# A change to a kernel

A Trainium2 kernel in Tile. Each change is traced through the code before it is run; then its result is given, and at the end why.

## The inputs

From the reference program:

~~~python
kernel_name = 'mk_prb_d1_jaxref_r4_e43d69'
_drawn_inputs = setup_inputs
def setup_inputs(seed: int=0):
    np.random.seed(seed)
    _w = jnp.asarray
    def _L0_attn_setup():
        import jax, jax.numpy as jnp
        import numpy as np
        import math
        D_MODEL = 256
        NUM_HEADS = 16
        D_HEAD = D_MODEL // NUM_HEADS
        N_FREQ = D_HEAD // 2 + 1
        COMPRESSION_RATIO = 0.5
        def _spectral_filter(t, mask):
            tf = jnp.fft.rfft(t, axis=-1)
            tf = tf * mask
            return jnp.fft.irfft(tf, n=t.shape[-1], axis=-1).astype(t.dtype)
        key = jax.random.key(seed)
        k_x, k_qkv, k_out, k_b, k_m = jax.random.split(key, 5)
        B, S = (2, 512)
        x = jax.random.normal(k_x, (B, S, D_MODEL), dtype=jnp.float32)
        w_qkv = jax.random.normal(k_qkv, (D_MODEL, 3 * D_MODEL), dtype=jnp.float32) / math.sqrt(D_MODEL)
        w_out = jax.random.normal(k_out, (D_MODEL, D_MODEL), dtype=jnp.float32) / math.sqrt(D_MODEL)
        b_out = jax.random.normal(k_b, (D_MODEL,), dtype=jnp.float32) * 0.01
        init_logit = math.log(COMPRESSION_RATIO / (1.0 - COMPRESSION_RATIO))
        mask_logits = init_logit + 0.1 * jax.random.normal(k_m, (N_FREQ,), dtype=jnp.float32)
        return {'x': x, 'w_qkv': w_qkv, 'w_out': w_out, 'b_out': b_out, 'mask_logits': mask_logits}
    _L0_attn_in = _L0_attn_setup()
    def _L0_ffn_setup():
        import jax, jax.numpy as jnp
        import numpy as np
        import math
        BETA = 0.9
        THRESHOLD = 1.0
        NUM_STEPS = 5
        ALPHA = 2.0
        @jax.custom_vjp
        def spike_fn(u):
            return (u > 0).astype(u.dtype)
        def _spike_fwd(u):
            return (spike_fn(u), u)
        def _spike_bwd(u, g):
            s = jnp.pi / 2.0 * ALPHA * u
            return (g * (ALPHA / 2.0) / (1.0 + s * s),)
        spike_fn.defvjp(_spike_fwd, _spike_bwd)
        key = jax.random.key(seed)
        k1, k2, k3 = jax.random.split(key, 3)
        n_embd = 256
        x = jax.random.normal(k1, (4, 512, n_embd), dtype=jnp.float32)
        W_fc = jax.random.normal(k2, (4 * n_embd, n_embd), dtype=jnp.float32) / math.sqrt(n_embd)
        W_proj = jax.random.normal(k3, (n_embd, 4 * n_embd), dtype=jnp.float32) / math.sqrt(4 * n_embd)
        return {'x': x, 'W_fc': W_fc, 'W_proj': W_proj}
    _L0_ffn_in = _L0_ffn_setup()
    _d = {'L0_attn_x': _L0_attn_in['x'], 'L0_attn_w_qkv': _L0_attn_in['w_qkv'], 'L0_attn_w_out': _L0_attn_in['w_out'], 'L0_attn_b_out': _L0_attn_in['b_out'], 'L0_attn_mask_logits': _L0_attn_in['mask_logits'], 'L0_ffn_W_fc': _L0_ffn_in['W_fc'], 'L0_ffn_W_proj': _L0_ffn_in['W_proj']}
    _x0 = _d['L0_attn_x']
    _d['L0_attn_x'] = jax.random.normal(jax.random.fold_in(jax.random.key(seed), 1), (2, 2048, 256), dtype=_x0.dtype)
    del _x0
    return _d
def setup_inputs(seed=0):
    import zlib
    import numpy as np
    out = dict(_drawn_inputs(seed))
    spreads = {}
    factors = {'L0_attn_b_out': 7.009, 'L0_attn_mask_logits': 35.705}
    for name, (base, spread) in spreads.items():
        noise = np.random.default_rng([zlib.crc32(name.encode()), seed]).standard_normal(out[name].shape)
        drawn = base * np.exp(spread * noise) if base else spread * noise
        out[name] = jnp.asarray(drawn.astype(out[name].dtype))
    for name, factor in factors.items():
        out[name] = (out[name] * factor).astype(out[name].dtype)
    return out
~~~

## The kernel

This version passes the check below.

~~~python
import math
from collections import deque
from contextlib import ExitStack, contextmanager, nullcontext
import numpy as np
import concourse.bass as bass
import concourse.tile as tile
from concourse import mybir
from concourse.bass import ds
from concourse.masks import make_identity
from concourse._compat import with_exitstack
F32 = mybir.dt.float32
FR = mybir.dt.float32r
I32 = mybir.dt.int32
AF = mybir.ActivationFunctionType
ALU = mybir.AluOpType
AX = mybir.AxisListType
B, S, D = 2, 2048, 256
H, DH = 16, 16
FF = 1024
P = 128
CH = 512
NCHB = S // CH
KT = S // P
NPR = H // 2
HS = S // 2
VW = 3 * DH
BETA, NSTEP = 0.9, 5
EPS = 1e-5
RATE = 0.385
@with_exitstack
def block_kernel(ctx: ExitStack, tc: tile.TileContext, x, w_qkv, w_out, b_out, mask_logits, w_fc, w_proj, basis, out):
    nc = tc.nc
    PSUM = bass.MemoryType.PSUM
    xf = x.rearrange("b s d -> (b s) d")
    of = out.rearrange("b s d -> (b s) d")
    qd = tc.dram_tile([B, H, 2, DH, S], F32, name="qd")
    kd = tc.dram_tile([B, H, 2, DH, S], F32, name="kd")
    nd = tc.dram_tile([B, H, 2, S], F32, name="nd")
    vd = tc.dram_tile([B, NPR, P, KT * 2 * DH], F32, name="vd")
    xd = tc.dram_tile([B * NCHB, P, 2 * CH], F32, name="xd")
    based = tc.dram_tile([B * S, D], F32, name="based")
    const = ctx.enter_context(tc.tile_pool(name="const", bufs=1))
    ps_s = ctx.enter_context(tc.tile_pool(name="ps_s", bufs=3, space=PSUM))
    ps_a = ctx.enter_context(tc.tile_pool(name="ps_a", bufs=1, space=PSUM))
    ps_f = ctx.enter_context(tc.tile_pool(name="ps_f", bufs=1, space=PSUM))
    def slot(name):
        return ps_s.tile([P, 2, 512], F32, tag="s", name=name)
    def f32(ap):
        return ap.bitcast(F32)
    def copy(eng, dst, src):
        (nc.scalar.copy if eng is nc.scalar else eng.tensor_copy)(dst, src)
    def split(hi, lo, src, eng):
        copy(eng, hi, src)
        nc.vector.tensor_tensor(lo, src, f32(hi), ALU.subtract)
    def mm3(o, ah, al, bh, bl, first, last):
        nc.tensor.matmul(o, al, bh, start=first, stop=False)
        nc.tensor.matmul(o, ah, bl, start=False, stop=False)
        nc.tensor.matmul(o, ah, bh, start=False, stop=last)
    halves = []
    def bank_pro(name):
        if not halves:
            t = slot(name)
            halves.extend([t[:, 1, :], t[:, 0, :]])
        return halves.pop()
    def bank_fill(name):
        return ps_f.tile([P, 512], F32, tag="f", name=name)
    wq_h = const.tile([P, 2, 3 * D], FR, tag="wq_h", name="wq_h")
    wq_l = const.tile([P, 2, 3 * D], FR, tag="wq_l", name="wq_l")
    wo_h = const.tile([P, 2, D], FR, tag="wo_h", name="wo_h")
    wo_l = const.tile([P, 2, D], FR, tag="wo_l", name="wo_l")
    fc_h = const.tile([P, 2, FF], FR, tag="fc_h", name="fc_h")
    fc_l = const.tile([P, 2, FF], FR, tag="fc_l", name="fc_l")
    pj_h = const.tile([P, 8, D], FR, tag="pj_h", name="pj_h")
    pj_l = const.tile([P, 8, D], FR, tag="pj_l", name="pj_l")
    bo = const.tile([P, D], F32, tag="bo", name="bo")
    smx = const.tile([P, 8], F32, tag="smx", name="smx")
    smn = const.tile([P, 8], F32, tag="smn", name="smn")
    nhalf = const.tile([P, 4], F32, tag="nhalf", name="nhalf")
    hones = const.tile([P, 2, H], FR, tag="hones", name="hones")
    kss = [const.tile([P, S], FR, tag=f"ks_{i}", name=f"ks_{i}") for i in range(2)]
    vps = [const.tile([P, KT * VW + DH], F32, tag=f"vp_{i}", name=f"vp_{i}") for i in range(2)]
    ident = const.tile([P, P], F32, tag="ident", name="ident")
    kmx = {}
    def load_x(c, wk, queue):
        t = wk.tile([P, 4, D], F32, tag="x", name=f"x_{c}")
        queue.dma_start(t, xf[c * CH:(c + 1) * CH, :].rearrange("(j p) d -> p j d", p=P))
        return t
    def project(c, xt, bank, ev, wk):
        b, cb = divmod(c, NCHB)
        cols = slice(cb * CH, (cb + 1) * CH)
        st = wk.tile([P, 4, 6], F32, tag="st", name=f"st_{c}")
        mv = wk.tile([P, 4, 2], F32, tag="mv", name=f"mv_{c}")
        for j in range(4):
            nc.vector.bn_stats(st[:, j, :], xt[:, j, :])
            nc.vector.bn_aggr(mv[:, j, :], st[:, j, :])
        ve = wk.tile([P, 4], F32, tag="ve", name=f"ve_{c}")
        nc.vector.tensor_scalar_add(ve, mv[:, :, 1], EPS)
        rs = wk.tile([P, 4], F32, tag="rs", name=f"rs_{c}")
        nc.gpsimd.tensor_tensor(rs, ve, nhalf, ALU.pow)
        t2 = wk.tile([P, 4], F32, tag="t2", name=f"t2_{c}")
        nc.vector.tensor_mul(t2, rs, rs)
        nc.vector.tensor_mul(t2, t2, ve)
        nc.vector.tensor_scalar(t2, t2, -0.5, 1.5, ALU.mult, ALU.add)
        nc.vector.tensor_mul(rs, rs, t2)
        xn = wk.tile([P, 4, D], F32, tag="xn", name=f"xn_{c}")
        for j in range(4):
            nc.vector.tensor_scalar(xn[:, j, :], xt[:, j, :], mv[:, j, 0:1], rs[:, j:j + 1], ALU.subtract, ALU.mult)
        yield
        xh = wk.tile([P, 2, CH], FR, tag="xh", name=f"xh_{c}")
        xl = wk.tile([P, 2, CH], FR, tag="xl", name=f"xl_{c}")
        for o in range(2):
            t = bank(f"xt_{c}_{o}")
            for j in range(4):
                nc.tensor.transpose(t[:, j * P:(j + 1) * P], xn[:, j, o * P:(o + 1) * P], ident)
            copy(ev, xt[:, 2 * o:2 * o + 2, :], t.rearrange("p (j d) -> p j d", j=2))
            nc.vector.tensor_copy(xh[:, o, :], xt[:, 2 * o:2 * o + 2, :].rearrange("p j d -> p (j d)"))
            nc.vector.tensor_tensor(xl[:, o, :], xt[:, 2 * o:2 * o + 2, :].rearrange("p j d -> p (j d)"), f32(xh[:, o, :]), ALU.subtract)
            yield
        nc.sync.dma_start(xd[c], xt.rearrange("p j d -> p (j d)"))
        sqs = []
        for w in range(2):
            for g in range(2):
                col = w * D + g * P
                t = bank(f"qk_{c}_{w}_{g}")
                for o in range(2):
                    mm3(t, wq_h[:, o, col:col + P], wq_l[:, o, col:col + P], xh[:, o, :], xl[:, o, :], o == 0, o == 1)
                th = wk.tile([P, CH], FR, tag="qh", name=f"qh_{c}_{w}_{g}")
                tl = wk.tile([P, CH], FR, tag="ql", name=f"ql_{c}_{w}_{g}")
                split(th, tl, t, ev)
                dst = (qd, kd)[w]
                for n, part in enumerate((th, tl)):
                    nc.sync.dma_start(dst[b, 8 * g:8 * g + 8, n, :, cols], f32(part))
                sq = wk.tile([P, CH], FR, tag=f"sq{2 * w + g}", name=f"sq_{c}_{w}_{g}")
                nc.gpsimd.tensor_tensor(sq, f32(th), f32(th), ALU.mult)
                sqs.append(sq)
                yield
        vst = wk.tile([P, NPR, 4, 2 * DH], F32, tag="vst", name=f"vst_{c}")
        for u in range(2):
            t = bank(f"v_{c}_{u}").rearrange("p (j d) -> p j d", j=2)
            for j in range(2):
                r = (2 * u + j) * P
                for o in range(2):
                    mm3(t[:, j, :], xh[:, o, r:r + P], xl[:, o, r:r + P], wq_h[:, o, 2 * D:], wq_l[:, o, 2 * D:], o == 0, o == 1)
                copy(ev, vst[:, :, 2 * u + j, :], t[:, j, :].rearrange("p (r e) -> p r e", e=2 * DH))
            yield
        for w in range(2):
            t = bank(f"nps_{c}_{w}")
            for g in range(2):
                nc.tensor.matmul(t[0:H, :], hones[:, g, :], sqs[2 * w + g], start=g == 0, stop=g == 1)
            if w == 0:
                nq = wk.tile([H, CH], FR, tag="nq", name=f"nq_{c}", bufs=1)
                nc.vector.tensor_scalar_mul(nq, t[0:H, :], -0.505)
                nc.sync.dma_start(nd[b, :, 0, cols], f32(nq))
            else:
                if cb == 0:
                    kmx[b] = const.tile([H, NCHB], F32, tag=f"kmx_{b}", name=f"kmx_{b}")
                nc.vector.reduce_max(kmx[b][:, cb:cb + 1], t[0:H, :], axis=AX.X)
            yield
        n = 4 * 2 * DH
        nc.sync.dma_start(vd[b, :, :, cb * n:(cb + 1) * n].rearrange("r p n -> p r n"), vst.rearrange("p r j n -> p r (j n)"))
        if cb == NCHB - 1:
            km = wk.tile([H, 1], F32, tag="km", name=f"km_{b}")
            nc.vector.reduce_max(km, kmx[b], axis=AX.X)
            nc.vector.tensor_scalar_mul(km, km, -0.505)
            kr = wk.tile([H, CH], FR, tag="nq", name=f"kr_{b}", bufs=1)
            nc.vector.tensor_copy(kr, km.to_broadcast((H, CH)))
            for g in range(NCHB):
                nc.sync.dma_start(nd[b, :, 1, g * CH:(g + 1) * CH], f32(kr))
    with ExitStack() as pa:
        wp = pa.enter_context(tc.tile_pool(name="wp", bufs=1))
        xp = pa.enter_context(tc.tile_pool(name="xp", bufs=2))
        mk = wp.tile([9, 1], F32, tag="mk", name="mk")
        with nc.allow_non_contiguous_dma(reason="a column of nine values"):
            nc.scalar.dma_start(mk, mask_logits.rearrange("(f o) -> f o", o=1))
        bas = wp.tile([P, 2 * P], F32, tag="bas", name="bas")
        nc.scalar.dma_start(bas, basis)
        xs = {0: load_x(0, xp, nc.sync)}
        wqkv = wp.tile([P, 2, 3 * D], F32, tag="wqkv", name="wqkv")
        nc.scalar.dma_start(wqkv, w_qkv.rearrange("(o p) c -> p o c", p=P))
        for c in range(1, NCHB):
            xs[c] = load_x(c, xp, nc.sync)
        wfc = wp.tile([P, 8, D], F32, tag="wfc", name="wfc")
        nc.scalar.dma_start(wfc, w_fc.rearrange("(o p) d -> p o d", p=P))
        wpj = wp.tile([P, 2, FF], F32, tag="wpj", name="wpj")
        nc.scalar.dma_start(wpj, w_proj.rearrange("(o p) f -> p o f", p=P))
        wo = wp.tile([P, 2, D], F32, tag="wo", name="wo")
        nc.scalar.dma_start(wo, w_out.rearrange("(o p) c -> p o c", p=P))
        nc.scalar.dma_start(bo, b_out.rearrange("(o c) -> o c", o=1).to_broadcast((P, D)))
        make_identity(nc, ident)
        nc.gpsimd.memset(nhalf, -0.5)
        ones_f = wp.tile([P, 2, H], F32, tag="ones_f", name="ones_f")
        nc.gpsimd.memset(ones_f, 1.0)
        for o in range(2):
            nc.gpsimd.affine_select(out=ones_f[:, o, :], in_=ones_f[:, o, :], compare_op=ALU.is_ge, fill=0.0,
                                    base=16 * 8 * o, channel_multiplier=1, pattern=[[-16, H]])
            nc.gpsimd.affine_select(out=ones_f[:, o, :], in_=ones_f[:, o, :], compare_op=ALU.is_ge, fill=0.0,
                                    base=15 - 16 * 8 * o, channel_multiplier=-1, pattern=[[16, H]])
        nc.vector.tensor_copy(hones, ones_f)
        for i in range(2):
            nc.gpsimd.memset(f32(kss[i]), 1.0)
            nc.gpsimd.memset(vps[i], 1.0)
        nc.scalar.activation(mk, mk, AF.Exp, scale=-1.0)
        nc.vector.tensor_scalar_add(mk, mk, 1.0)
        nc.vector.reciprocal(mk, mk)
        cps = bank_pro("cps")
        nc.tensor.matmul(cps[:, 0:1], bas[0:9, P:], mk, start=True, stop=True)
        mb = wp.tile([P, P], F32, tag="mb", name="mb")
        mr = wp.tile([P, 1], F32, tag="mr", name="mr")
        nc.vector.tensor_copy(mr, cps[:, 0:1])
        nc.vector.tensor_scalar(mb, bas[:, 0:P], mr, 0.5, ALU.mult, ALU.mult)
        nc.tensor.matmul(cps[:, P:2 * P], mb, bas[:, 0:P], start=True, stop=True)
        cbd = wp.tile([P, P], F32, tag="cbd", name="cbd")
        nc.vector.tensor_copy(cbd, cps[:, P:2 * P])
        split(wq_h[:, :, 2 * D:], wq_l[:, :, 2 * D:], wqkv[:, :, 2 * D:], nc.scalar)
        wT = wp.tile([P, 2, 2 * D], F32, tag="wT", name="wT")
        tv = wT.rearrange("p a b -> p (a b)").rearrange("p (c o d) -> p c o d", c=4, o=2)
        for h in range(2):
            t = bank_pro(f"wt_{h}")
            for cb in range(2):
                for o in range(2):
                    nc.tensor.transpose(t[:, (2 * cb + o) * P:(2 * cb + o + 1) * P], wqkv[:, o, (2 * h + cb) * P:(2 * h + cb + 1) * P], ident)
            nc.scalar.copy(wT[:, h, :], t)
        for o in range(2):
            t = bank_pro(f"wf_{o}")
            for cb in range(4):
                nc.tensor.matmul(t[:, cb * P:(cb + 1) * P], tv[:, cb, o, :], cbd, start=True, stop=True)
            split(wq_h[:, o, 0:2 * D], wq_l[:, o, 0:2 * D], t, nc.scalar)
        for c in range(NCHB):
            for _ in project(c, xs[c], bank_pro, nc.scalar, xp):
                pass
        for o in range(2):
            for g in range(2):
                t = bank_pro(f"fct_{o}_{g}")
                for f in range(4):
                    nc.tensor.transpose(t[:, f * P:(f + 1) * P], wfc[:, 4 * g + f, o * P:(o + 1) * P], ident)
                split(fc_h[:, o, g * 512:(g + 1) * 512], fc_l[:, o, g * 512:(g + 1) * 512], t, nc.scalar)
        for g in range(4):
            t = bank_pro(f"pjt_{g}")
            for f in range(2):
                for o in range(2):
                    nc.tensor.transpose(t[:, (2 * f + o) * P:(2 * f + o + 1) * P], wpj[:, o, (2 * g + f) * P:(2 * g + f + 1) * P], ident)
            split(pj_h[:, 2 * g:2 * g + 2, :], pj_l[:, 2 * g:2 * g + 2, :], t.rearrange("p (f d) -> p f d", f=2), nc.scalar)
        split(wo_h, wo_l, wo, nc.vector)
    halves.clear()
    qp = ctx.enter_context(tc.tile_pool(name="qp", bufs=2))
    pp = ctx.enter_context(tc.tile_pool(name="pp", bufs=5))
    ap_ = ctx.enter_context(tc.tile_pool(name="ap", bufs=1))
    fp = ctx.enter_context(tc.tile_pool(name="fp", bufs=1))
    wk = ctx.enter_context(tc.tile_pool(name="wk", bufs=1))
    def ffn(c):
        xT = wk.tile([P, 2, CH], F32, tag="xn", name=f"xT_{c}")
        nc.sync.dma_start(xT.rearrange("p o t -> p (o t)"), xd[c])
        xb = wk.tile([P, 4, D], F32, tag="xb", name=f"xb_{c}")
        nc.sync.dma_start(xb, xf[c * CH:(c + 1) * CH, :].rearrange("(j p) d -> p j d", p=P))
        xh = wk.tile([P, 2, CH], FR, tag="fxh", name=f"fxh_{c}")
        xl = wk.tile([P, 2, CH], FR, tag="fxl", name=f"fxl_{c}")
        for o in range(2):
            split(xh[:, o, :], xl[:, o, :], xT[:, o, :], nc.vector)
        yield
        for j in range(4):
            nc.gpsimd.tensor_tensor(xb[:, j, :], xb[:, j, :], bo, ALU.add)
        for u in range(2):
            t0 = u * 256
            hh = fp.tile([P, 8, 256], FR, tag="hh", name=f"hh_{c}_{u}")
            hl = fp.tile([P, 8, 256], FR, tag="hl", name=f"hl_{c}_{u}")
            for g in range(4):
                t = bank_fill(f"h_{c}_{u}_{g}").rearrange("p (f t) -> p f t", f=2)
                for f in range(2):
                    col = (2 * g + f) * P
                    for o in range(2):
                        mm3(t[:, f, :], fc_h[:, o, col:col + P], fc_l[:, o, col:col + P],
                            xh[:, o, t0:t0 + 256], xl[:, o, t0:t0 + 256], o == 0, o == 1)
                r = fp.tile([P, 2, 256], F32, tag="r", name=f"r_{c}_{u}_{g}", bufs=2)
                nc.vector.tensor_scalar_max(r, t, 0.0)
                nc.vector.tensor_mul(r, r, t)
                nc.vector.tensor_copy(hh[:, 2 * g:2 * g + 2, :], r)
                nc.vector.tensor_tensor(hl[:, 2 * g:2 * g + 2, :], r, f32(hh[:, 2 * g:2 * g + 2, :]), ALU.subtract)
                yield
            t = bank_fill(f"y_{c}_{u}").rearrange("p (j d) -> p j d", j=2)
            for j in range(2):
                for f in range(8):
                    mm3(t[:, j, :], hh[:, f, j * P:(j + 1) * P], hl[:, f, j * P:(j + 1) * P],
                        pj_h[:, f, :], pj_l[:, f, :], f == 0, f == 7)
                    if f in (3, 7) and (j, f) != (1, 7):
                        yield
            y = fp.tile([P, 2, D], F32, tag="y", name=f"y_{c}_{u}")
            nc.vector.tensor_copy(y, t)
            n = fp.tile([P, 2, D], F32, tag="n", name=f"n_{c}_{u}")
            cnt = fp.tile([P, 2, D], F32, tag="cnt", name=f"cnt_{c}_{u}")
            un = fp.tile([P, 2, D], F32, tag="un", name=f"un_{c}_{u}")
            xu = xb[:, 2 * u:2 * u + 2, :]
            def step(y=y, n=n, cnt=cnt, un=un):
                yield nc.vector.scalar_tensor_tensor(un, n, BETA, y, ALU.mult, ALU.subtract)
                yield nc.vector.scalar_tensor_tensor(n, n, -1.0, un, ALU.is_lt, ALU.add)
                yield nc.vector.scalar_tensor_tensor(cnt, n, -1.0, cnt, ALU.is_lt, ALU.add)
            def lif(u=u, y=y, n=n, cnt=cnt, xu=xu, step=step):
                yield nc.vector.tensor_scalar_mul(n, y, -1.0)
                yield nc.vector.tensor_single_scalar(cnt, n, -1.0, op=ALU.is_lt)
                for _ in range(1, NSTEP):
                    yield from step()
                yield nc.vector.scalar_tensor_tensor(xu, cnt, 1.0 / NSTEP, xu, ALU.mult, ALU.add)
                if u == 1:
                    nc.sync.dma_start(based[c * CH:(c + 1) * CH, :].rearrange("(j p) d -> p j d", p=P), xb)
                    done.add(("ffn", c))
            later.append(lif())
            yield
    def project_late(c):
        xt = load_x(c, wk, nc.sync)
        yield
        yield from project(c, xt, bank_fill, nc.vector, wk)
    done = set()
    later = deque()
    def vector(n):
        while n and later:
            try:
                next(later[0])
                n -= 1
            except StopIteration:
                later.popleft()
    parts = {}
    def outp(b, half, bank, tags):
        bts = {}
        def load(g):
            row = b * S + half * HS + g * 256
            bts[g] = fp.tile([P, 2, D], F32, tag=tags[g], name=f"bt_{b}_{half}_{g}")
            nc.sync.dma_start(bts[g], based[row:row + 256, :].rearrange("(j p) d -> p j d", p=P))
        ahead = len(set(tags))
        for g in range(ahead):
            load(g)
        yield
        for g in range(4):
            row = b * S + half * HS + g * 256
            bt = bts[g]
            t = bank(f"o_{b}_{half}_{g}").rearrange("p (j d) -> p j d", j=2)
            for j in range(2):
                r = (2 * g + j) * P
                for o in range(2):
                    ah, al = parts[b, half][o]
                    mm3(t[:, j, :], ah[:, r:r + P], al[:, r:r + P], wo_h[:, o, :], wo_l[:, o, :], o == 0, o == 1)
            nc.vector.tensor_tensor(bt, t, bt, ALU.add)
            nc.sync.dma_start(of[row:row + 256, :].rearrange("(j p) d -> p j d", p=P), bt)
            if g + ahead < 4:
                load(g + ahead)
            yield
    def normalise(b, half, o, at, lt):
        idx = (b * 2 + half) * 2 + o
        ah = ap_.tile([P, HS], FR, tag=f"ah_{o}", name=f"ah_{idx}")
        al = ap_.tile([P, HS], FR, tag=f"al_{o}", name=f"al_{idx}")
        parts.setdefault((b, half), []).append((ah, al))
        for g in range(4):
            c = slice(g * 256, (g + 1) * 256)
            if not ready(idx):
                yield nc.vector.reciprocal(lt[:, c], lt[:, c])
            yield nc.vector.tensor_mul(at[:, c], at[:, c], lt[:, c])
            yield nc.vector.tensor_copy(ah[:, c], at[:, c])
            yield nc.vector.tensor_tensor(al[:, c], at[:, c], f32(ah[:, c]), ALU.subtract)
        done.add(("norm", idx))
        yield nc.vector.reduce_max(smx[:, idx:idx + 1], lt, axis=AX.X)
        yield nc.vector.tensor_reduce(smn[:, idx:idx + 1], lt, axis=AX.X, op=ALU.min)
    def ready(idx):
        return idx == 7
    behind = []
    @contextmanager
    def in_order(main=True):
        with tc.issue_after(behind[0]) if behind else nullcontext():
            yield
        if main:
            behind[:] = [next(i for i in reversed(nc.cur_bb.bb.instructions) if i.engine == mybir.EngineType.PE)]
    units = [(b, half, pr) for b in range(B) for half in range(2) for pr in range(NPR)]
    stacks = {}
    def load_unit(u):
        b, half, pr = units[u]
        qs = qp.tile([P, HS], FR, tag="qs", name=f"qs_{u}")
        ks, vp = kss[u % 2], vps[u % 2]
        for i in range(2):
            h, r = 2 * pr + i, 64 * i
            ks_, qs_, cols = f32(ks), f32(qs), slice(half * HS, (half + 1) * HS)
            nc.sync.dma_start(ks_[r:r + 2 * DH, :], kd[b, h].rearrange("t e s -> (t e) s"))
            nc.sync.dma_start(ks_[r + 2 * DH:r + 3 * DH, :], kd[b, h, 0])
            nc.sync.dma_start(qs_[r:r + DH, :], qd[b, h, 0, :, cols])
            nc.sync.dma_start(qs_[r + DH:r + 3 * DH, :], qd[b, h, :, :, cols].rearrange("t e s -> (t e) s"))
            nc.sync.dma_start(qs_[r + 3 * DH:r + 3 * DH + 2, :], nd[b, h, :, cols])
        nc.sync.dma_start(vp[:, 0:KT * VW].rearrange("p (k e) -> p k e", e=VW)[:, :, DH:], vd[b, pr].rearrange("p (k e) -> p k e", e=2 * DH))
        stacks[u] = (qs, ks, vp)
    pts = {}
    def scores(s):
        u, kt, c = s // 32, s // 2 % KT, s % 2
        qs, ks, _ = stacks[u]
        t = slot(f"sc_{s}")
        for i in range(2):
            r = 64 * i
            rows = slice(r, r + 3 * DH + 2)
            nc.tensor.matmul(t[:, i, :], ks[rows, kt * P:(kt + 1) * P], qs[rows, c * 512:(c + 1) * 512], start=True, stop=True)
        pt = pp.tile([P, 2, 512], F32, tag="p", name=f"p_{s}")
        nc.scalar.activation(pt, t, AF.Exp)
        pts[s] = pt
    accs = {}
    def values(g):
        u, kt = divmod(g, KT)
        if kt == 0:
            accs[u] = ps_a.tile([P, 512], F32, tag="acc", name=f"acc_{u}")
        vp = stacks[u][2]
        for q in (1, 2, 3, 0):
            c, i = divmod(q, 2)
            c0 = kt * VW + i * 2 * DH
            nc.tensor.matmul(accs[u][32 * q:32 * q + 32, :], vp[:, c0:c0 + 32], pts[2 * g + c][:, i, :],
                             start=kt == 0, stop=kt == KT - 1, tile_position=(0, 32 * q))
        del pts[2 * g], pts[2 * g + 1]
    tiles = {}
    def drain(u):
        b, half, pr = units[u]
        o, m = divmod(pr, 4)
        if m == 0:
            tiles[o] = (ap_.tile([P, HS], F32, tag="at", name=f"at_{u}"), ap_.tile([P, HS], F32, tag="lt", name=f"lt_{u}"))
        at, lt = tiles[o]
        osb = ap_.tile([P, 512], F32, tag="osb", name=f"osb_{u}")
        nc.vector.tensor_copy(osb, accs.pop(u))
        orc = osb
        if ready(u // 4):
            orc = ap_.tile([P, 512], F32, tag="orc", name=f"orc_{u}")
            for h in range(2):
                nc.vector.reciprocal(orc[:, h * 256:(h + 1) * 256], osb[:, h * 256:(h + 1) * 256])
        for q in range(4):
            c, i = divmod(q, 2)
            rows, cols = slice(32 * m + 16 * i, 32 * m + 16 * i + 16), slice(c * 512, (c + 1) * 512)
            v0, l0 = 32 * q + 16 * (1 - i), 32 * q + 16 * i
            nc.sync.dma_start(at[rows, cols], osb[v0:v0 + 16, :])
            nc.sync.dma_start(lt[rows, cols], orc[l0:l0 + 16, :])
        if m == 3:
            later.append(normalise(b, half, o, at, lt))
    queue = [ffn(0), ffn(1), (0, 0), *[project_late(c) for c in range(NCHB, 2 * NCHB)], ffn(2), ffn(3), (0, 1),
             ffn(4), ffn(5), (1, 0), ffn(6), ffn(7)]
    started = set()
    def start(i):
        if i < len(queue) and not isinstance(queue[i], tuple) and id(queue[i]) not in started:
            started.add(id(queue[i]))
            next(queue[i])
    def advance(period):
        while queue:
            at_ = 0
            if isinstance(queue[0], tuple):
                b, half = queue[0]
                i = b * 2 + half
                if {("norm", 2 * i), ("norm", 2 * i + 1), ("ffn", 2 * i), ("ffn", 2 * i + 1)} <= done:
                    queue[0] = outp(b, half, bank_fill, ("bt_0", "bt_1") * 2)
                    started.add(id(queue[0]))
                else:
                    at_ = 1
                    if at_ == len(queue):
                        return
            start(at_)
            j = at_ + 1
            if j < len(queue) and isinstance(queue[j], tuple):
                j += 1
            if j < len(queue):
                start(j)
            try:
                next(queue[at_])
                return
            except StopIteration:
                queue.pop(at_)
    load_unit(0)
    load_unit(1)
    ns = 32 * len(units)
    npd = ns // 2
    turns = [[("s", s) for s in range(4)]]
    credit = 0.0
    for g in range(npd):
        first = g % KT == 0 and g
        credit += RATE
        turns.append([("s", 2 * g + 4), *[("f", g)] * bool(first), ("v", g), ("s", 2 * g + 5)])
        credit -= bool(first)
        while credit >= 1:
            credit -= 1
            turns[-1].append(("f", g))
    for what, n in (t for turn in turns for t in turn):
        if what == "s" and n < ns:
            with in_order():
                scores(n)
        elif what == "f":
            with in_order(False):
                advance(n)
        elif what == "v":
            with in_order():
                values(n)
            if n % KT == KT - 1:
                u = n // KT
                drain(u)
                if u + 2 < len(units):
                    load_unit(u + 2)
            vector(2)
            if n == npd - KT:
                vector(100)
                assert not queue
                last = outp(B - 1, 1, bank_pro, ("y", "n", "cnt", "un"))
                next(last)
    while ("norm", 7) not in done:
        vector(1)
    for _ in last:
        pass
    vector(100)
_INS = ['L0_attn_x', 'L0_attn_w_qkv', 'L0_attn_w_out', 'L0_attn_b_out', 'L0_attn_mask_logits', 'L0_ffn_W_fc', 'L0_ffn_W_proj']
_OUT = ((B, S, D), 'float32')
def _basis():
    n = np.arange(DH)
    a = np.zeros((DH, DH))
    for r in range(9):
        a[r] = np.cos(2 * np.pi * r * n / DH) * math.sqrt((1 if r in (0, 8) else 2) / DH)
    for r in range(9, 16):
        a[r] = np.sin(2 * np.pi * (r - 8) * n / DH) * math.sqrt(2 / DH)
    out = np.zeros((DH, 8, 8, DH))
    for h in range(8):
        out[:, h, h, :] = a
    sel = np.zeros((P, P))
    for f in range(9):
        sel[f, 8 * f:8 * f + 8] = 1
        if 1 <= f <= 7:
            sel[f, 64 + 8 * f:72 + 8 * f] = 1
    return np.concatenate([out.reshape(P, P), sel], axis=1).astype(np.float32)
def kernel(**inputs):
    import concourse.bacc as _bacc
    from concourse.bass_utils import run_bass_kernel_spmd as _run
    nc = _bacc.Bacc("TRN2", target_bir_lowering=False, num_devices=1)
    arrays, args = {}, []
    for name in _INS:
        a = np.ascontiguousarray(inputs[name])
        arrays[f"in_{name}"] = a
        args.append(nc.dram_tensor(f"in_{name}", a.shape, mybir.dt.from_np(a.dtype), kind="ExternalInput").ap())
    arrays["basis"] = _basis()
    args.append(nc.dram_tensor("basis", (P, 2 * P), F32, kind="ExternalInput").ap())
    args.append(nc.dram_tensor("out_0", _OUT[0], mybir.dt.from_np(np.dtype(_OUT[1])), kind="ExternalOutput").ap())
    with tile.TileContext(nc) as tc:
        block_kernel(tc, *args)
    r = _run(nc, [arrays], core_ids=[0])
    return r.results[0]["out_0"]
~~~

## The check

Each version is built for the chip and then run in the instruction-level simulator with its race detector on. The run must end, and the outputs must be finite and agree with the reference within bounds. A version can fail by a data race, a semaphore race, a deadlock, NaN or inf, wrong values, a read of memory that it has not written, or a refusal by the build. The simulator fills memory that was never written with NaN and refuses most reads of bytes that still belong to an earlier tile. Tile gives a tile its slot at its first write; tiles of one tag take their slots in the order in which the code first writes them, while other ready work may be reordered; a deadlock over slots is found when the kernel is built.

## Change 1, to the kernel above

~~~diff
--- before.py
+++ after.py
@@ -26,7 +26,7 @@
 VW = 3 * DH
 BETA, NSTEP = 0.9, 5
 EPS = 1e-5
-RATE = 0.385
+RATE = 0.352
 @with_exitstack
 def block_kernel(ctx: ExitStack, tc: tile.TileContext, x, w_qkv, w_out, b_out, mask_logits, w_fc, w_proj, basis, out):
     nc = tc.nc
@@ -40,6 +40,7 @@
     xd = tc.dram_tile([B * NCHB, P, 2 * CH], F32, name="xd")
     based = tc.dram_tile([B * S, D], F32, name="based")
     const = ctx.enter_context(tc.tile_pool(name="const", bufs=1))
+    fp = ctx.enter_context(tc.tile_pool(name="fp", bufs=1))
     ps_s = ctx.enter_context(tc.tile_pool(name="ps_s", bufs=3, space=PSUM))
     ps_a = ctx.enter_context(tc.tile_pool(name="ps_a", bufs=1, space=PSUM))
     ps_f = ctx.enter_context(tc.tile_pool(name="ps_f", bufs=1, space=PSUM))
@@ -81,8 +82,8 @@
     vps = [const.tile([P, KT * VW + DH], F32, tag=f"vp_{i}", name=f"vp_{i}") for i in range(2)]
     ident = const.tile([P, P], F32, tag="ident", name="ident")
     kmx = {}
-    def load_x(c, wk, queue):
-        t = wk.tile([P, 4, D], F32, tag="x", name=f"x_{c}")
+    def load_x(c, wk, queue, bufs):
+        t = wk.tile([P, 4, D], F32, tag="x", name=f"x_{c}", bufs=bufs)
         queue.dma_start(t, xf[c * CH:(c + 1) * CH, :].rearrange("(j p) d -> p j d", p=P))
         return t
     def project(c, xt, bank, ev, wk):
@@ -130,7 +131,7 @@
                 dst = (qd, kd)[w]
                 for n, part in enumerate((th, tl)):
                     nc.sync.dma_start(dst[b, 8 * g:8 * g + 8, n, :, cols], f32(part))
-                sq = wk.tile([P, CH], FR, tag=f"sq{2 * w + g}", name=f"sq_{c}_{w}_{g}")
+                sq = wk.tile([P, CH], FR, tag=f"sq{2 * w + g}", name=f"sq_{c}_{w}_{g}", bufs=1)
                 nc.gpsimd.tensor_tensor(sq, f32(th), f32(th), ALU.mult)
                 sqs.append(sq)
                 yield
@@ -166,6 +167,72 @@
             nc.vector.tensor_copy(kr, km.to_broadcast((H, CH)))
             for g in range(NCHB):
                 nc.sync.dma_start(nd[b, :, 1, g * CH:(g + 1) * CH], f32(kr))
+    done = set()
+    later = deque()
+    def vector(n):
+        while n and later:
+            try:
+                next(later[0])
+                n -= 1
+            except StopIteration:
+                later.popleft()
+    def ffn(c, bank):
+        xb = fp.tile([P, 4, D], F32, tag="xb", name=f"xb_{c}")
+        nc.sync.dma_start(xb, xf[c * CH:(c + 1) * CH, :].rearrange("(j p) d -> p j d", p=P))
+        xh = fp.tile([P, 2, CH], FR, tag="fxh", name=f"fxh_{c}")
+        xl = fp.tile([P, 2, CH], FR, tag="fxl", name=f"fxl_{c}")
+        for o in range(2):
+            xT = fp.tile([P, CH], F32, tag="r", name=f"xT_{c}_{o}", bufs=2)
+            nc.sync.dma_start(xT, xd[c, :, o * CH:(o + 1) * CH])
+            split(xh[:, o, :], xl[:, o, :], xT, nc.vector)
+        yield
+        for j in range(4):
+            nc.gpsimd.tensor_tensor(xb[:, j, :], xb[:, j, :], bo, ALU.add)
+        for u in range(2):
+            t0 = u * 256
+            hh = fp.tile([P, 8, 256], FR, tag="hh", name=f"hh_{c}_{u}")
+            hl = fp.tile([P, 8, 256], FR, tag="hl", name=f"hl_{c}_{u}")
+            for g in range(4):
+                t = bank(f"h_{c}_{u}_{g}").rearrange("p (f t) -> p f t", f=2)
+                for f in range(2):
+                    col = (2 * g + f) * P
+                    for o in range(2):
+                        mm3(t[:, f, :], fc_h[:, o, col:col + P], fc_l[:, o, col:col + P],
+                            xh[:, o, t0:t0 + 256], xl[:, o, t0:t0 + 256], o == 0, o == 1)
+                r = fp.tile([P, 2, 256], F32, tag="r", name=f"r_{c}_{u}_{g}", bufs=2)
+                nc.vector.tensor_scalar_max(r, t, 0.0)
+                nc.vector.tensor_mul(r, r, t)
+                nc.vector.tensor_copy(hh[:, 2 * g:2 * g + 2, :], r)
+                nc.vector.tensor_tensor(hl[:, 2 * g:2 * g + 2, :], r, f32(hh[:, 2 * g:2 * g + 2, :]), ALU.subtract)
+                yield
+            t = bank(f"y_{c}_{u}").rearrange("p (j d) -> p j d", j=2)
+            for j in range(2):
+                for f in range(8):
+                    mm3(t[:, j, :], hh[:, f, j * P:(j + 1) * P], hl[:, f, j * P:(j + 1) * P],
+                        pj_h[:, f, :], pj_l[:, f, :], f == 0, f == 7)
+                    if f in (3, 7) and (j, f) != (1, 7):
+                        yield
+            y = fp.tile([P, 2, D], F32, tag="y", name=f"y_{c}_{u}")
+            nc.vector.tensor_copy(y, t)
+            n = fp.tile([P, 2, D], F32, tag="n", name=f"n_{c}_{u}")
+            cnt = fp.tile([P, 2, D], F32, tag="cnt", name=f"cnt_{c}_{u}")
+            un = fp.tile([P, 2, D], F32, tag="un", name=f"un_{c}_{u}")
+            xu = xb[:, 2 * u:2 * u + 2, :]
+            def step(y=y, n=n, cnt=cnt, un=un):
+                yield nc.vector.scalar_tensor_tensor(un, n, BETA, y, ALU.mult, ALU.subtract)
+                yield nc.vector.scalar_tensor_tensor(n, n, -1.0, un, ALU.is_lt, ALU.add)
+                yield nc.vector.scalar_tensor_tensor(cnt, n, -1.0, cnt, ALU.is_lt, ALU.add)
+            def lif(u=u, y=y, n=n, cnt=cnt, xu=xu, step=step):
+                yield nc.vector.tensor_scalar_mul(n, y, -1.0)
+                yield nc.vector.tensor_single_scalar(cnt, n, -1.0, op=ALU.is_lt)
+                for _ in range(1, NSTEP):
+                    yield from step()
+                yield nc.vector.scalar_tensor_tensor(xu, cnt, 1.0 / NSTEP, xu, ALU.mult, ALU.add)
+                if u == 1:
+                    nc.sync.dma_start(based[c * CH:(c + 1) * CH, :].rearrange("(j p) d -> p j d", p=P), xb)
+                    done.add(("ffn", c))
+            later.append(lif())
+            yield
     with ExitStack() as pa:
         wp = pa.enter_context(tc.tile_pool(name="wp", bufs=1))
         xp = pa.enter_context(tc.tile_pool(name="xp", bufs=2))
@@ -174,15 +241,15 @@
             nc.scalar.dma_start(mk, mask_logits.rearrange("(f o) -> f o", o=1))
         bas = wp.tile([P, 2 * P], F32, tag="bas", name="bas")
         nc.scalar.dma_start(bas, basis)
-        xs = {0: load_x(0, xp, nc.sync)}
+        xs = {0: load_x(0, xp, nc.sync, 3)}
         wqkv = wp.tile([P, 2, 3 * D], F32, tag="wqkv", name="wqkv")
         nc.scalar.dma_start(wqkv, w_qkv.rearrange("(o p) c -> p o c", p=P))
+        wfc = fp.tile([P, 8, D], F32, tag="hh", name="wfc")
+        nc.scalar.dma_start(wfc, w_fc.rearrange("(o p) d -> p o d", p=P))
+        wpj = fp.tile([P, 2, FF], F32, tag="hl", name="wpj")
+        nc.scalar.dma_start(wpj, w_proj.rearrange("(o p) f -> p o f", p=P))
         for c in range(1, NCHB):
-            xs[c] = load_x(c, xp, nc.sync)
-        wfc = wp.tile([P, 8, D], F32, tag="wfc", name="wfc")
-        nc.scalar.dma_start(wfc, w_fc.rearrange("(o p) d -> p o d", p=P))
-        wpj = wp.tile([P, 2, FF], F32, tag="wpj", name="wpj")
-        nc.scalar.dma_start(wpj, w_proj.rearrange("(o p) f -> p o f", p=P))
+            xs[c] = load_x(c, xp, nc.sync, 3)
         wo = wp.tile([P, 2, D], F32, tag="wo", name="wo")
         nc.scalar.dma_start(wo, w_out.rearrange("(o p) c -> p o c", p=P))
         nc.scalar.dma_start(bo, b_out.rearrange("(o c) -> o c", o=1).to_broadcast((P, D)))
@@ -225,9 +292,6 @@
             for cb in range(4):
                 nc.tensor.matmul(t[:, cb * P:(cb + 1) * P], tv[:, cb, o, :], cbd, start=True, stop=True)
             split(wq_h[:, o, 0:2 * D], wq_l[:, o, 0:2 * D], t, nc.scalar)
-        for c in range(NCHB):
-            for _ in project(c, xs[c], bank_pro, nc.scalar, xp):
-                pass
         for o in range(2):
             for g in range(2):
                 t = bank_pro(f"fct_{o}_{g}")
@@ -240,83 +304,21 @@
                 for o in range(2):
                     nc.tensor.transpose(t[:, (2 * f + o) * P:(2 * f + o + 1) * P], wpj[:, o, (2 * g + f) * P:(2 * g + f + 1) * P], ident)
             split(pj_h[:, 2 * g:2 * g + 2, :], pj_l[:, 2 * g:2 * g + 2, :], t.rearrange("p (f d) -> p f d", f=2), nc.scalar)
+        for c in range(NCHB):
+            for _ in project(c, xs[c], bank_pro, nc.scalar, xp):
+                pass
+        for _ in ffn(0, bank_pro):
+            vector(4)
         split(wo_h, wo_l, wo, nc.vector)
     halves.clear()
     qp = ctx.enter_context(tc.tile_pool(name="qp", bufs=2))
     pp = ctx.enter_context(tc.tile_pool(name="pp", bufs=5))
     ap_ = ctx.enter_context(tc.tile_pool(name="ap", bufs=1))
-    fp = ctx.enter_context(tc.tile_pool(name="fp", bufs=1))
     wk = ctx.enter_context(tc.tile_pool(name="wk", bufs=1))
-    def ffn(c):
-        xT = wk.tile([P, 2, CH], F32, tag="xn", name=f"xT_{c}")
-        nc.sync.dma_start(xT.rearrange("p o t -> p (o t)"), xd[c])
-        xb = wk.tile([P, 4, D], F32, tag="xb", name=f"xb_{c}")
-        nc.sync.dma_start(xb, xf[c * CH:(c + 1) * CH, :].rearrange("(j p) d -> p j d", p=P))
-        xh = wk.tile([P, 2, CH], FR, tag="fxh", name=f"fxh_{c}")
-        xl = wk.tile([P, 2, CH], FR, tag="fxl", name=f"fxl_{c}")
-        for o in range(2):
-            split(xh[:, o, :], xl[:, o, :], xT[:, o, :], nc.vector)
-        yield
-        for j in range(4):
-            nc.gpsimd.tensor_tensor(xb[:, j, :], xb[:, j, :], bo, ALU.add)
-        for u in range(2):
-            t0 = u * 256
-            hh = fp.tile([P, 8, 256], FR, tag="hh", name=f"hh_{c}_{u}")
-            hl = fp.tile([P, 8, 256], FR, tag="hl", name=f"hl_{c}_{u}")
-            for g in range(4):
-                t = bank_fill(f"h_{c}_{u}_{g}").rearrange("p (f t) -> p f t", f=2)
-                for f in range(2):
-                    col = (2 * g + f) * P
-                    for o in range(2):
-                        mm3(t[:, f, :], fc_h[:, o, col:col + P], fc_l[:, o, col:col + P],
-                            xh[:, o, t0:t0 + 256], xl[:, o, t0:t0 + 256], o == 0, o == 1)
-                r = fp.tile([P, 2, 256], F32, tag="r", name=f"r_{c}_{u}_{g}", bufs=2)
-                nc.vector.tensor_scalar_max(r, t, 0.0)
-                nc.vector.tensor_mul(r, r, t)
-                nc.vector.tensor_copy(hh[:, 2 * g:2 * g + 2, :], r)
-                nc.vector.tensor_tensor(hl[:, 2 * g:2 * g + 2, :], r, f32(hh[:, 2 * g:2 * g + 2, :]), ALU.subtract)
-                yield
-            t = bank_fill(f"y_{c}_{u}").rearrange("p (j d) -> p j d", j=2)
-            for j in range(2):
-                for f in range(8):
-                    mm3(t[:, j, :], hh[:, f, j * P:(j + 1) * P], hl[:, f, j * P:(j + 1) * P],
-                        pj_h[:, f, :], pj_l[:, f, :], f == 0, f == 7)
-                    if f in (3, 7) and (j, f) != (1, 7):
-                        yield
-            y = fp.tile([P, 2, D], F32, tag="y", name=f"y_{c}_{u}")
-            nc.vector.tensor_copy(y, t)
-            n = fp.tile([P, 2, D], F32, tag="n", name=f"n_{c}_{u}")
-            cnt = fp.tile([P, 2, D], F32, tag="cnt", name=f"cnt_{c}_{u}")
-            un = fp.tile([P, 2, D], F32, tag="un", name=f"un_{c}_{u}")
-            xu = xb[:, 2 * u:2 * u + 2, :]
-            def step(y=y, n=n, cnt=cnt, un=un):
-                yield nc.vector.scalar_tensor_tensor(un, n, BETA, y, ALU.mult, ALU.subtract)
-                yield nc.vector.scalar_tensor_tensor(n, n, -1.0, un, ALU.is_lt, ALU.add)
-                yield nc.vector.scalar_tensor_tensor(cnt, n, -1.0, cnt, ALU.is_lt, ALU.add)
-            def lif(u=u, y=y, n=n, cnt=cnt, xu=xu, step=step):
-                yield nc.vector.tensor_scalar_mul(n, y, -1.0)
-                yield nc.vector.tensor_single_scalar(cnt, n, -1.0, op=ALU.is_lt)
-                for _ in range(1, NSTEP):
-                    yield from step()
-                yield nc.vector.scalar_tensor_tensor(xu, cnt, 1.0 / NSTEP, xu, ALU.mult, ALU.add)
-                if u == 1:
-                    nc.sync.dma_start(based[c * CH:(c + 1) * CH, :].rearrange("(j p) d -> p j d", p=P), xb)
-                    done.add(("ffn", c))
-            later.append(lif())
-            yield
     def project_late(c):
-        xt = load_x(c, wk, nc.sync)
+        xt = load_x(c, wk, nc.sync, 1)
         yield
         yield from project(c, xt, bank_fill, nc.vector, wk)
-    done = set()
-    later = deque()
-    def vector(n):
-        while n and later:
-            try:
-                next(later[0])
-                n -= 1
-            except StopIteration:
-                later.popleft()
     parts = {}
     def outp(b, half, bank, tags):
         bts = {}
@@ -428,8 +430,8 @@
             nc.sync.dma_start(lt[rows, cols], orc[l0:l0 + 16, :])
         if m == 3:
             later.append(normalise(b, half, o, at, lt))
-    queue = [ffn(0), ffn(1), (0, 0), *[project_late(c) for c in range(NCHB, 2 * NCHB)], ffn(2), ffn(3), (0, 1),
-             ffn(4), ffn(5), (1, 0), ffn(6), ffn(7)]
+    queue = [ffn(1, bank_fill), (0, 0), *[project_late(c) for c in range(NCHB, 2 * NCHB)], ffn(2, bank_fill), ffn(3, bank_fill), (0, 1),
+             ffn(4, bank_fill), ffn(5, bank_fill), (1, 0), ffn(6, bank_fill), ffn(7, bank_fill)]
     started = set()
     def start(i):
         if i < len(queue) and not isinstance(queue[i], tuple) and id(queue[i]) not in started:
~~~

### Trace

1. The diff, in order.
 - `RATE` 0.385 to 0.352: the spacing of "f" turns.
 - `fp` opens right after `const`, so it is live during the prologue.
 - `load_x` takes `bufs`: tag "x" has 3 slots in `xp`, 1 in `wk`.
 - The `sq` tags get `bufs=1`.
 - `done`, `later`, `vector` and `ffn` move up. `ffn` takes `bank`; xb, fxh and fxl go from `wk` to `fp`, one slot each. `xT` becomes two [P, 512] tiles in `fp` tag "r", `bufs=2`; it was one tile in `wk` tag "xn".
 - wfc and wpj take `fp` tags "hh" and "hl"; their loads move before the later x loads.
 - The fc and pj preparation moves before `project`; `ffn(0, bank_pro)` runs in the prologue with `vector(4)`.
 - The old `fp` and `ffn` go; `queue` starts with `ffn(1, bank_fill)`.

2. Space, prologue, bytes per partition. `const` is about 73,584. `fp`: xb, fxh and fxl 12,288; r 4,096; hh and hl 16,384; y, n, cnt, un 8,192; bt_0 and bt_1 4,096; total 45,056. `wp` is about 14,500. `xp`: x 12,288, xn 8,192, xh and xl 16,384, qh and ql 8,192, sq 8,192, vst 8,192, nq 2,048, small ones about 500; about 64,000. The sum is near 197,200 against roughly 212,992 usable by the Trainium skill's SBUF page. It fits.

3. Space, main part. const about 73,600 + fp 45,056 + qp 8,192 + pp 20,480 + ap 28,672 + wk 35,072 = about 211,100, only about 1,700 under the limit. The old `wk` held xb, fxh and fxl (12,288 more) and the old `fp` 12,288 less. No other tag changed there, so the sum equals the passing one byte for byte.

4. wfc in "hh": 8·256·4 = 8,192 bytes, the same as hh. The last reads of wfc are the `fct` transposes, those of wpj the `pjt` ones, and neither needs hh_0_0 or hl_0_0. The one-slot handover closes there. x_3 waits for x_0's slot, released by chunk 0's reads and its store to `xd`; none of them needs x_3.

5. Who writes what `ffn(0)` reads? `xd[0]` is stored by `project(0)` as `p (j d)`, so columns o·512 to o·512+511 are the transposed half o. `xd[c, :, o * CH:(o + 1) * CH]` reads the same layout. fc and pj are split before, and bo is loaded earlier. PSUM: `bank_pro` gives [P, 512] halves, so `rearrange("p (f t) -> p f t", f=2)` yields 256 columns each. Shapes and bytes agree.

6. Does the LIF work keep up in the prologue? One `lif` issues 2 + 4·3 + 1 = 15 vector instructions. lif(u=0) gets 4 at the last yield of u=0, then 4 per g yield, and is finished by g=2, before `y_0_1` is written. lif(u=1) has 4 done at the end and 11 left in `later`. They use only `fp` tiles, and `fp` stays open, so leaving the `pa` scope strands nothing.

7. First "f" turn: credit reaches 1.056 at g=2. lif(0, u=1) then has 10 of 15 done. `start(0)` traces ffn(1)'s first part; xb_1 waits for xb_0, whose remaining users are DVE work and one store. j=1 is the tuple (0, 0), so j=2 starts `project_late(4)`, which takes tag "x" in `wk`. The "r" order is r_0_1_3, xT_1_0, xT_1_1, r_1_0_0. fxh_1 can be written once the prologue's h matmuls end, so both xT tiles free and r_1_0_0 proceeds.

8. Now a middle stretch: `..., project_late(7), ffn(2), ffn(3), (0, 1)`. With `project_late(7)` current, or an outp just before ffn(2), ffn(2) is started: xT_2_0 and xT_2_1 are written and split into fxh_2 and fxl_2. When ffn(2) becomes current, `advance` runs `start(j)` with j = ffn(3) before `next(queue[at_])`. A tuple (0, 0) still at the front only makes at_ 1 and j 2, the same pair.

9. So the code's order of first writes in tag "r" is xT_2_0, xT_2_1, xT_3_0, xT_3_1, r_2_0_0, r_2_0_1 and on. With two slots, xT_3_0 and xT_3_1 take both after the ffn(2) splits, and r_2_0_0 needs xT_3_0 released.

10. What releases xT_3_0? Its last reader is `split(xh[:, o, :], xl[:, o, :], xT, nc.vector)`, which writes fxh_3 and fxl_3. Those tags have one slot each, held by fxh_2 and fxl_2 until the last h matmul of ffn(2), h_2_1_3.

11. Can h_2_1_3 run without r_2_0_0? h tiles come from `bank_fill`, tag "f", one slot. h_2_0_1 needs h_2_0_0 released, and its readers are `nc.vector.tensor_scalar_max(r, t, 0.0)` and the following multiply, with r = r_2_0_0. So r_2_0_0 waits for xT_3_0, which waits for fxh_3, which waits for fxh_2, which waits for h_2_1_3, which waits for h_2_0_0, which waits for r_2_0_0. The cycle is closed.

12. Could reordering break it? r_2_0_0 would have to take a slot before xT_3_0, but tiles of one tag are first written in code order. In the old code xT lived in `wk` tag "xn" and could wait there full while "r" kept turning, so the same early start was harmless. The pairs ffn(4), ffn(5) and ffn(6), ffn(7) form the same cycle.

13. Remaining places. `RATE` lower: (512 turns)·0.352 gives about 180 "f" steps less the deductions, and `assert not queue` at g = 496 depends on the count. Needed: 7 ffn at about 17 resumptions, 4 project_late at about 13, 3 outp at about 5, near 180 less merged ends. That is close and not settled on paper. A failed assert would stop tracing, but the ffn(0) steps removed make up for roughly the rate cut: 16 steps saved against 0.033·496, also 16. The margin therefore stays near the old one.

14. Weighing: space, layouts and prologue order close. The slot cycle over "r", "fxh" and "f" does not depend on timing and is met when the build assigns slots, before any data moves. The forecast is a deadlock found at build.

Verdict before the run: it deadlocks (chance of passing: 4 in 100).

### Result

The version deadlocked.

~~~text
DeadlockException: Deadlock detected!
Tile fxh_3_5073 (needed by I-5077, InstTensorCopy from kernel.py::52) is waiting for a slot of tag 'fxh' of pool 'fp' (bufs=1); all of that tag's slots are held by fxh_2_4427.
Tile r_2_0_0_5102 (needed by I-5103, InstTensorScalarPtr from kernel.py::203) is waiting for a slot of tag 'r' of pool 'fp' (bufs=2); all of that tag's slots are held by xT_3_0_5075, xT_3_1_5079.
Tile h_2_0_1_5149 (needed by I-5150, InstMatmult from kernel.py::57) is waiting for a slot of tag 'f' of pool 'ps_f' (bufs=1); all of that tag's slots are held by h_2_0_0_5089.
Tile xb_3_5071 (needed by I-5072, InstDMACopy from kernel.py::181) is waiting for a slot of tag 'xb' of pool 'fp' (bufs=1); all of that tag's slots are held by xb_2_4425.
Tile ah_4_8068 (needed by I-8086, InstTensorCopy from kernel.py::357) is waiting for a slot of tag 'ah_0' of pool 'ap' (bufs=1); all of that tag's slots are held by ah_2_5198.
Tile at_20_8353 (needed by I-8357, InstDMACopy from kernel.py::429) is waiting for a slot of tag 'at' of pool 'ap' (bufs=1); all of that tag's slots are held by at_16_6960.
Tile osb_21_8738 (needed by I-8739, InstTensorCopy from kernel.py::419) is waiting for a slot of tag 'osb' of pool 'ap' (bufs=1); all of that tag's slots are held by osb_20_8355.
Tile acc_22_8782 (needed by I-8783, InstMatmult from kernel.py::408) is waiting for a slot of tag 'acc' of pool 'ps_a' (bufs=1); all of that tag's slots are held by acc_21_8440.
Tile qs_24_9107 (needed by I-9110, InstDMACopy from kernel.py::382) is waiting for a slot of tag 'qs' of pool 'qp' (bufs=2); all of that tag's slots are held by qs_22_8365, qs_23_8748.
If the tiles on a line above must be live at the same time, raise bufs= for their tag or give some of them another tag.
  line 534, in kernel: with tile.TileContext(nc) as tc:
~~~

## Trying a fix

Steps 8 to 12 found it: xT_3_0_5075 and xT_3_1_5079 fill both "r" slots, r_2_0_0_5102 waits there, fxh_3_5073 waits for fxh_2_4427, and h_2_0_1_5149 waits for h_2_0_0_5089. Staging can leave "r"; loading into `xl`, split in place, costs no bytes.

~~~diff
--- before.py
+++ after.py
@@ -183,7 +183,6 @@
         xl = fp.tile([P, 2, CH], FR, tag="fxl", name=f"fxl_{c}")
         for o in range(2):
-            xT = fp.tile([P, CH], F32, tag="r", name=f"xT_{c}_{o}", bufs=2)
-            nc.sync.dma_start(xT, xd[c, :, o * CH:(o + 1) * CH])
-            split(xh[:, o, :], xl[:, o, :], xT, nc.vector)
+            nc.sync.dma_start(f32(xl[:, o, :]), xd[c, :, o * CH:(o + 1) * CH])
+            split(xh[:, o, :], xl[:, o, :], f32(xl[:, o, :]), nc.vector)
         yield
         for j in range(4):
~~~

An early ffn(3) now waits only for fxl_2 and fxh_2 and holds no "r" slot, so the h tiles of ffn(2) drain; the pairs 4, 5 and 6, 7 likewise. No space is added. The copy to `xh` reads the source before the subtraction overwrites each element in place, so values stay equal. Tracing reached the end, so `assert not queue` held. Left are a tight space total and a fault after scheduling. Chance of passing: 86 in 100.

The patched version passed the check.

The run confirms the patch in the simulator; it was not run on a chip. It cures the slot cycle for the check, for the later ffn pairs too, and keeps the change's moves except `xT`. It gives up loading `xd` while `xl` is still in use. The forecast's "waits only for fxl_2 and fxh_2" is false: xb_3 also waits for xb_2. No other place needs mending.

## Why change 1 failed

The deciding rule is that first writes of one tag keep the order of the code, so early tiles must not fill all the slots of their tag while the release of each depends on a later tile of that tag. The rule comes from the stated check. The early start also stood in the passing kernel. There `xT` used `wk` tag "xn", so a staging tile that waited full took no slot from the r tiles.

On a chip. The build stops while the instructions are being ordered, so no program exists and nothing reaches a chip.

The trace in hindsight. Steps 8 to 11 decided it and hold.

Step 13 is false in its counts:
- "about 17 resumptions": 16, since 17 yields include the one taken by `start`.
- "about 13": 11 per project_late.
- "less the deductions": each deduction has its own ("f", g).
- "near 180": 7·16 + 4·11 + 3·5 = 171, plus one call for the final pop, against 175 offered before the assert at g = 496 (174 from the credit of turns 0 to 495, and the one placed before that turn's "v").

Step 13 left the assert open. Tracing reached the scheduler, so `assert not queue` held in the failing version. The failing build does not show the values of step 5. The patched version reads `xd` by the same slices and its values agreed, which supports that step.

To carry over. When a tile moves to a tag shared with a later stage and its generator is started early, list that tag's first writes in issue order. Then check that the early tiles cannot hold all the tag's slots while the release of each depends, directly or through other tags, on a later tile of the same tag that still needs a slot.
